# Rebalancing of the PSUM banks in node_relations (input transpose and residual projection) and of the order of its VectorE stages

A Trainium2 kernel in raw Bass, reviewed for correctness before it was run.

## The reference

~~~python
import numpy as np
import jax
import jax.numpy as jnp
def _softmax(x, axis=-1):
    return jax.nn.softmax(x, axis=axis)
def _gelu(x):
    return jax.nn.gelu(x, approximate=True)
def _silu(x):
    return jax.nn.silu(x)
def _sigmoid(x):
    return jax.nn.sigmoid(x)
def _layernorm(x, axis=-1, eps=1e-05):
    m = jnp.mean(x, axis=axis, keepdims=True)
    v = jnp.var(x, axis=axis, keepdims=True)
    return (x - m) / jnp.sqrt(v + eps)
def _scatter_add(tgt, idx, src, axis=0):
    return tgt.at[idx].add(src)
def _segment_sum(src, seg, n):
    return jax.ops.segment_sum(src, seg, n)
kernel_name = 'mk_gnn_resnorm_d4_gnn_r32_83a416'
def setup_inputs(seed: int=0):
    np.random.seed(seed)
    _w = jnp.asarray
    def _rec_inputs():
        import jax
        import jax.numpy as jnp
        _gk = jax.random.key(seed)
        x = -0.000202 + 1 * jax.random.normal(jax.random.fold_in(_gk, 1), (50000, 128), jnp.float32)
        src = jax.random.randint(jax.random.fold_in(_gk, 2), (50000,), 0, 50000, jnp.int32)
        dst = jnp.minimum((50000 * jax.random.uniform(jax.random.fold_in(_gk, 3), (50000,)) ** 2.0).astype(jnp.int32), 49999)
        _o = jnp.argsort(dst, stable=True)
        src = src[_o]
        dst = dst[_o]
        edge_attr_64 = 0.000167468 + 1.0002 * jax.random.normal(jax.random.fold_in(_gk, 13), (50000, 64), jnp.float32)
        edge_type_100 = jax.random.randint(jax.random.fold_in(_gk, 15), (50000,), 0, 100, jnp.int32)
        return (x, src, dst, edge_attr_64, edge_type_100)
    x, src, dst, edge_attr_64, edge_type_100 = _rec_inputs()
    def _L0_gnn_setup():
        import jax, jax.numpy as jnp
        import numpy as np
        N_NODES = 50000
        N_EDGES = 25000
        IN_CH = 128
        OUT_CH = 128
        key = jax.random.key(seed)
        k1, k2, k3, k4 = jax.random.split(key, 4)
        x = jax.random.normal(k1, (N_NODES, IN_CH), dtype=jnp.float32)
        edge_index = jax.random.randint(k2, (2, N_EDGES), 0, N_NODES, dtype=jnp.int64)
        lim = 1.0 / np.sqrt(2 * IN_CH)
        W = jax.random.uniform(k3, (OUT_CH, 2 * IN_CH), dtype=jnp.float32, minval=-lim, maxval=lim)
        b = jax.random.uniform(k4, (OUT_CH,), dtype=jnp.float32, minval=-lim, maxval=lim)
        return {'x': x, 'edge_index': edge_index, 'W': W, 'b': b}
    _L0_gnn_all = _L0_gnn_setup()
    _L0_gnn_in = {k: v for k, v in _L0_gnn_all.items() if k in ('W', 'b')}
    del _L0_gnn_all
    def _L1_gnn_setup():
        import jax, jax.numpy as jnp
        import numpy as np
        N = 3125
        E = 20000
        WIDTH = 128
        NUM_FEATURES = 64
        def _linear_relu(h, W, b):
            return jax.nn.relu(h @ W + b)
        key = jax.random.key(seed)
        k = jax.random.split(key, 8)
        x = jax.random.normal(k[0], (N, WIDTH), dtype=jnp.float32)
        e = jax.random.randint(k[1], (2, E), 0, N, dtype=jnp.int32)
        e_feat = jax.random.normal(k[2], (E, NUM_FEATURES), dtype=jnp.float32)
        s_e = 1.0 / np.sqrt(WIDTH + NUM_FEATURES)
        s_m = 1.0 / np.sqrt(2 * WIDTH)
        W_edge = jax.random.uniform(k[3], (WIDTH + NUM_FEATURES, WIDTH), jnp.float32, -s_e, s_e)
        b_edge = jax.random.uniform(k[4], (WIDTH,), jnp.float32, -s_e, s_e)
        W_mlp = jax.random.uniform(k[5], (2 * WIDTH, WIDTH), jnp.float32, -s_m, s_m)
        b_mlp = jax.random.uniform(k[6], (WIDTH,), jnp.float32, -s_m, s_m)
        return {'x': x, 'e': e, 'e_feat': e_feat, 'W_edge': W_edge, 'b_edge': b_edge, 'W_mlp': W_mlp, 'b_mlp': b_mlp}
    _L1_gnn_all = _L1_gnn_setup()
    _L1_gnn_in = {k: v for k, v in _L1_gnn_all.items() if k in ('W_edge', 'b_edge', 'W_mlp', 'b_mlp')}
    del _L1_gnn_all
    def _L2_gnn_setup():
        import jax, jax.numpy as jnp
        import numpy as np
        N_NODES = 50000
        N_EDGES = 25000
        IN_DIM = 128
        OUT_DIM = 128
        NUM_RELS = 100
        NUM_BASES = 4
        key = jax.random.key(seed)
        ks = jax.random.split(key, 8)
        h = jax.random.normal(ks[0], (N_NODES, IN_DIM), dtype=jnp.float32)
        norm = jax.random.uniform(ks[1], (N_NODES, 1), dtype=jnp.float32)
        src = jax.random.randint(ks[2], (N_EDGES,), 0, N_NODES, dtype=jnp.int32)
        dst = jax.random.randint(ks[3], (N_EDGES,), 0, N_NODES, dtype=jnp.int32)
        rel_type = jax.random.randint(ks[4], (N_EDGES,), 0, NUM_RELS, dtype=jnp.int32)
        basis_weights = jax.random.normal(ks[5], (NUM_BASES, IN_DIM, OUT_DIM), dtype=jnp.float32) * (2.0 / np.sqrt(IN_DIM + OUT_DIM))
        coefficients = jax.random.normal(ks[6], (NUM_RELS, NUM_BASES), dtype=jnp.float32) * (1.0 / np.sqrt(NUM_RELS + NUM_BASES))
        loop_weight = jax.random.normal(ks[7], (IN_DIM, OUT_DIM), dtype=jnp.float32) * (2.0 / np.sqrt(IN_DIM + OUT_DIM))
        return {'h': h, 'norm': norm, 'src': src, 'dst': dst, 'rel_type': rel_type, 'basis_weights': basis_weights, 'coefficients': coefficients, 'loop_weight': loop_weight}
    _L2_gnn_all = _L2_gnn_setup()
    _L2_gnn_in = {k: v for k, v in _L2_gnn_all.items() if k in ('basis_weights', 'coefficients', 'loop_weight')}
    del _L2_gnn_all
    def _L3_gnn_setup():
        import jax, jax.numpy as jnp
        import numpy as np
        N, E, IN, H, C = (50000, 25000, 128, 4, 32)
        HC = H * C
        EPS = 1e-05
        NEG_SLOPE = 0.2
        def _bn(z, gamma, beta):
            mu = z.mean(0)
            var = z.var(0)
            return (z - mu) * jax.lax.rsqrt(var + EPS) * gamma + beta
        def _ln(z, gamma, beta):
            mu = z.mean(-1, keepdims=True)
            var = z.var(-1, keepdims=True)
            return (z - mu) * jax.lax.rsqrt(var + EPS) * gamma + beta
        key = jax.random.key(seed)
        ks = jax.random.split(key, 12)
        s = 1.0 / np.sqrt(IN)
        return {'x': jax.random.normal(ks[0], (N, IN), jnp.float32), 'edge_index': jax.random.randint(ks[1], (2, E), 0, N, jnp.int64), 'W': jax.random.normal(ks[2], (IN, HC), jnp.float32) * s, 'att_src': jax.random.normal(ks[3], (H, C), jnp.float32) * s, 'att_dst': jax.random.normal(ks[4], (H, C), jnp.float32) * s, 'bias': jnp.zeros((HC,), jnp.float32), 'bn_gamma': jnp.ones((HC,), jnp.float32), 'bn_beta': jnp.zeros((HC,), jnp.float32), 'ln_gamma': jnp.ones((HC,), jnp.float32), 'ln_beta': jnp.zeros((HC,), jnp.float32), 'res_W': jax.random.normal(ks[5], (IN, HC), jnp.float32) * s, 'res_b': jnp.zeros((HC,), jnp.float32), 'bnres_gamma': jnp.ones((HC,), jnp.float32), 'bnres_beta': jnp.zeros((HC,), jnp.float32)}
    _L3_gnn_all = _L3_gnn_setup()
    _L3_gnn_in = {k: v for k, v in _L3_gnn_all.items() if k in ('W', 'att_src', 'att_dst', 'bias', 'bn_gamma', 'bn_beta', 'ln_gamma', 'ln_beta', 'res_W', 'res_b', 'bnres_gamma', 'bnres_beta')}
    del _L3_gnn_all
    return {'x': x, 'src': src, 'dst': dst, 'edge_attr_64': edge_attr_64, 'edge_type_100': edge_type_100, 'L0_gnn_W': _L0_gnn_in['W'], 'L0_gnn_b': _L0_gnn_in['b'], 'L1_gnn_W_edge': _L1_gnn_in['W_edge'], 'L1_gnn_b_edge': _L1_gnn_in['b_edge'], 'L1_gnn_W_mlp': _L1_gnn_in['W_mlp'], 'L1_gnn_b_mlp': _L1_gnn_in['b_mlp'], 'L2_gnn_basis_weights': _L2_gnn_in['basis_weights'], 'L2_gnn_coefficients': _L2_gnn_in['coefficients'], 'L2_gnn_loop_weight': _L2_gnn_in['loop_weight'], 'L3_gnn_W': _L3_gnn_in['W'], 'L3_gnn_att_src': _L3_gnn_in['att_src'], 'L3_gnn_att_dst': _L3_gnn_in['att_dst'], 'L3_gnn_bias': _L3_gnn_in['bias'], 'L3_gnn_bn_gamma': _L3_gnn_in['bn_gamma'], 'L3_gnn_bn_beta': _L3_gnn_in['bn_beta'], 'L3_gnn_ln_gamma': _L3_gnn_in['ln_gamma'], 'L3_gnn_ln_beta': _L3_gnn_in['ln_beta'], 'L3_gnn_res_W': _L3_gnn_in['res_W'], 'L3_gnn_res_b': _L3_gnn_in['res_b'], 'L3_gnn_bnres_gamma': _L3_gnn_in['bnres_gamma'], 'L3_gnn_bnres_beta': _L3_gnn_in['bnres_beta']}
def reference(x, src, dst, edge_attr_64, edge_type_100, L0_gnn_W, L0_gnn_b, L1_gnn_W_edge, L1_gnn_b_edge, L1_gnn_W_mlp, L1_gnn_b_mlp, L2_gnn_basis_weights, L2_gnn_coefficients, L2_gnn_loop_weight, L3_gnn_W, L3_gnn_att_src, L3_gnn_att_dst, L3_gnn_bias, L3_gnn_bn_gamma, L3_gnn_bn_beta, L3_gnn_ln_gamma, L3_gnn_ln_beta, L3_gnn_res_W, L3_gnn_res_b, L3_gnn_bnres_gamma, L3_gnn_bnres_beta):
    import jax
    import jax.numpy as jnp
    def _L0_gnn_ref(x, edge_index, W, b):
        import jax, jax.numpy as jnp
        import numpy as np
        N_NODES = 50000
        N_EDGES = 25000
        IN_CH = 128
        OUT_CH = 128
        src, dst = (edge_index[0], edge_index[1])
        n = x.shape[0]
        neigh = jax.ops.segment_sum(x[src], dst, num_segments=n)
        deg = jax.ops.segment_sum(jnp.ones((dst.shape[0],), dtype=x.dtype), dst, num_segments=n)
        neigh = neigh / jnp.maximum(deg, 1.0)[:, None]
        h = jnp.concatenate([x, neigh], axis=-1)
        out = h @ W.T + b
        norm = jnp.linalg.norm(out, axis=-1, keepdims=True)
        return out / jnp.maximum(norm, 1e-12)
    def _L1_gnn_ref(x, e, e_feat, W_edge, b_edge, W_mlp, b_mlp):
        import jax, jax.numpy as jnp
        import numpy as np
        N = 3125
        E = 20000
        WIDTH = 128
        NUM_FEATURES = 64
        def _linear_relu(h, W, b):
            return jax.nn.relu(h @ W + b)
        src, dst = (e[0], e[1])
        diffs = x[dst] - x[src]
        ef = diffs + _linear_relu(jnp.concatenate([diffs, e_feat], axis=1), W_edge, b_edge)
        maxes = jax.ops.segment_max(ef, dst, num_segments=x.shape[0])
        maxes = jnp.where(jnp.isneginf(maxes), 0.0, maxes)
        return x + _linear_relu(jnp.concatenate([x, maxes], axis=1), W_mlp, b_mlp)
    def _L2_gnn_ref(h, norm, src, dst, rel_type, basis_weights, coefficients, loop_weight):
        import jax, jax.numpy as jnp
        import numpy as np
        N_NODES = 50000
        N_EDGES = 25000
        IN_DIM = 128
        OUT_DIM = 128
        NUM_RELS = 100
        NUM_BASES = 4
        n_nodes = h.shape[0]
        num_bases = basis_weights.shape[0]
        loop_message = h @ loop_weight
        hb = jnp.einsum('ni,bio->bno', h, basis_weights)
        c_e = coefficients[rel_type]
        msg = c_e[:, 0, None] * hb[0][src]
        for b in range(1, num_bases):
            msg = msg + c_e[:, b, None] * hb[b][src]
        agg = jax.ops.segment_sum(msg, dst, num_segments=n_nodes)
        node_repr = agg * norm
        node_repr = node_repr + loop_message
        return jax.nn.relu(node_repr)
    def _L3_gnn_ref(x, edge_index, W, att_src, att_dst, bias, bn_gamma, bn_beta, ln_gamma, ln_beta, res_W, res_b, bnres_gamma, bnres_beta):
        import jax, jax.numpy as jnp
        import numpy as np
        N, E, IN, H, C = (50000, 25000, 128, 4, 32)
        HC = H * C
        EPS = 1e-05
        NEG_SLOPE = 0.2
        def _bn(z, gamma, beta):
            mu = z.mean(0)
            var = z.var(0)
            return (z - mu) * jax.lax.rsqrt(var + EPS) * gamma + beta
        def _ln(z, gamma, beta):
            mu = z.mean(-1, keepdims=True)
            var = z.var(-1, keepdims=True)
            return (z - mu) * jax.lax.rsqrt(var + EPS) * gamma + beta
        n = x.shape[0]
        loops = jnp.tile(jnp.arange(n, dtype=edge_index.dtype), (2, 1))
        ei = jnp.concatenate([edge_index, loops], axis=1)
        src, dst = (ei[0], ei[1])
        h = (x @ W).reshape(n, H, C)
        a_src = (h * att_src).sum(-1)
        a_dst = (h * att_dst).sum(-1)
        alpha = a_src[src] + a_dst[dst]
        alpha = jnp.where(alpha >= 0, alpha, NEG_SLOPE * alpha)
        m = jax.ops.segment_max(alpha, dst, num_segments=n)
        ex = jnp.exp(alpha - m[dst])
        denom = jax.ops.segment_sum(ex, dst, num_segments=n)
        alpha = ex / denom[dst]
        msg = h[src] * alpha[..., None]
        out = jax.ops.segment_sum(msg, dst, num_segments=n).reshape(n, HC) + bias
        out = _bn(out, bn_gamma, bn_beta)
        out = _ln(out, ln_gamma, ln_beta)
        identity = _bn(x @ res_W + res_b, bnres_gamma, bnres_beta)
        return jax.nn.relu(out + identity)
    edge_index = jnp.stack([src, dst])
    deg = jnp.maximum(jax.ops.segment_sum(jnp.ones(dst.shape, jnp.float32), dst, num_segments=50000), 1.0)
    deg_isqrt = deg ** (-0.5)
    x = _layernorm(x + _L0_gnn_ref(x, edge_index, L0_gnn_W, L0_gnn_b), axis=-1)
    x = _layernorm(x + _L1_gnn_ref(x, edge_index, edge_attr_64, L1_gnn_W_edge, L1_gnn_b_edge, L1_gnn_W_mlp, L1_gnn_b_mlp), axis=-1)
    x = _layernorm(x + _L2_gnn_ref(x, deg_isqrt[:, None], src, dst, edge_type_100, L2_gnn_basis_weights, L2_gnn_coefficients, L2_gnn_loop_weight), axis=-1)
    x = _layernorm(x + _L3_gnn_ref(x, edge_index, L3_gnn_W, L3_gnn_att_src, L3_gnn_att_dst, L3_gnn_bias, L3_gnn_bn_gamma, L3_gnn_bn_beta, L3_gnn_ln_gamma, L3_gnn_ln_beta, L3_gnn_res_W, L3_gnn_res_b, L3_gnn_bnres_gamma, L3_gnn_bnres_beta), axis=-1)
    return x
_drawn_inputs = setup_inputs
def setup_inputs(seed=0):
    import zlib
    import numpy as np
    out = dict(_drawn_inputs(seed))
    spreads = {'L3_gnn_bias': (0.0, 0.8),
     'L3_gnn_bn_gamma': (1.0, 0.2),
     'L3_gnn_bn_beta': (0.0, 0.1),
     'L3_gnn_ln_gamma': (1.0, 0.2),
     'L3_gnn_ln_beta': (0.0, 0.1),
     'L3_gnn_res_b': (0.0, 0.8),
     'L3_gnn_bnres_gamma': (1.0, 0.2),
     'L3_gnn_bnres_beta': (0.0, 0.1)}
    factors = {'L0_gnn_b': 8.0, 'L1_gnn_b_edge': 8.0, 'L1_gnn_b_mlp': 4.044}
    for name, (base, spread) in spreads.items():
        noise = np.random.default_rng([zlib.crc32(name.encode()), seed]).standard_normal(out[name].shape)
        drawn = base * np.exp(spread * noise) if base else spread * noise
        out[name] = jnp.asarray(drawn.astype(out[name].dtype))
    for name, factor in factors.items():
        out[name] = (out[name] * factor).astype(out[name].dtype)
    return out
~~~

## The kernel before

This version passed the check below.

Parts that the change does not touch are left out, as marked.

~~~python
import concourse.bass as bass
from concourse import mybir
from contextlib import ExitStack
N = 50000
F = 128
P = 128
K = 4
CH = P * K
NCH = -(-N // CH)
NP = NCH * CH
LAST = N - (NCH - 1) * CH
LO = 512
HI = NP // LO
H = 4
HC = F // H
W3 = F + 2 * H
NREL = 100
NBASE = 4
EF = 64
SLOTS = 8
EPS = 1e-5
BIG = 1e38
# ... lines 23 to 26 left out
ALU = mybir.AluOpType
ACT = mybir.ActivationFunctionType
AX = mybir.AxisListType
# ... lines 30 to 48 left out
class Room:
# ... lines 50 to 52 left out
    def sb(self, name, shape, dt=fp32):
        return self.ctx.enter_context(self.nc.sbuf_tensor(f"{self.tag}_{name}", shape, dt))
    def ps(self, name, shape=(P, 512)):
        return self.ctx.enter_context(self.nc.psum_tensor(f"{self.tag}_ps_{name}", list(shape), fp32))
    def sem(self, name):
        self.used.append(self.nc.alloc_semaphore(f"{self.tag}_{name}"))
# ... lines 59 to 75 left out
def prepare(nc, D, S):
    with ExitStack() as ctx:
# ... lines 78 to 129 left out
        def _(pool):
# ... lines 131 to 135 left out
            pool.memset(S["eps"][:, :], EPS).then_inc(s_id, 1)
            pool.memset(S["ident"][:, :], 0.0).then_inc(s_id, 1)
            pool.wait_ge(s_id, 5)
            pool.affine_select(out=S["ident"][:, :], in_=S["ident"][:, :], compare_op=ALU.not_equal, fill=1.0,
# ... lines 140 to 149 left out
def edge_sum_rows(nc, D, S):
    with ExitStack() as ctx:
# ... lines 152 to 281 left out
        def _(act):
            def leave(c, q, u):
                act.wait_ge(s_back, c + 1)
                if reused(c, SLOTS):
                    act.wait_ge(s_store[u], 16 * q)
                act.activation(out[:, u, :], ps_out[u % 2][:, :], ACT.Copy).then_inc(s_out, 1)
            run_chunks(act, (leave, 0))
def row_stats(dve, x, stats):
# ... lines 290 to 302 left out
def node_mean(nc, D, S):
    with ExitStack() as ctx:
# ... lines 305 to 389 left out
        def _(pe):
# ... lines 391 to 394 left out
            def turn(c, q, u):
# ... lines 396 to 398 left out
                if reused(c, 2):
                    pe.wait_ge(s_T, c - 1)
                for k in range(K):
                    pe.transpose(ps_x[u % 2][:, k * P:(k + 1) * P], x[:, u, k * F:(k + 1) * F], S["ident"][:, :])
# ... lines 403 to 406 left out
            def multiply(c, q, u):
                pe.wait_ge(s_T, c + 1)
                if reused(c, 2):
                    pe.wait_ge(s_y, c - 1)
# ... lines 411 to 418 left out
        def _(act):
            act.wait_ge(s_wps, 1)
            act.activation(wt[:, :], ps_x[0][:, 0:2 * F], ACT.Copy).then_inc(s_wt, 1)
            def copy(c, q, u):
                act.wait_ge(s_turned, c + 1)
                if reused(c, 2):
                    act.wait_ge(s_mm, c - 1)
                act.activation(xT[:, u % 2, :], ps_x[u % 2][:, :], ACT.Copy)
                act.activation(mT[:, u % 2, :], ps_m[u % 2][:, :], ACT.Copy).then_inc(s_T, 1)
            def squares(c, q, u):
                act.wait_ge(s_mm, c + 1)
# ... lines 430 to 445 left out
        def _(dve):
            def invert(c, q, u):
                dve.wait_ge(s_deg[u], 16 * (q + 1))
                if reused(c, SLOTS):
# ... lines 450 to 463 left out
            def norm_inverse(c, q, u):
                dve.wait_ge(s_rn, 2 * c + 1)
                dve.reciprocal(rn[:, u, :], nrm[:, u, :]).then_inc(s_rn, 1)
            def inverse(c, q, u):
                dve.wait_ge(s_sd, c + 1)
                dve.reciprocal(rs[:, u, :], sd[:, u, :]).then_inc(s_rs, 1)
            def residual(c, q, u):
                dve.wait_ge(s_rn, 2 * c + 2)
                if reused(c, SLOTS):
# ... lines 473 to 476 left out
                ins.then_inc(s_y, 1)
            def shifts(c, q, u):
                dve.wait_ge(s_rs, c + 1)
                dve.scalar_tensor_tensor(shift[:, u, :], mv[:, u, :, 0], -1.0, rs[:, u, :], ALU.mult, ALU.mult).then_inc(s_shift, 1)
# ... lines 481 to 488 left out
def edge_max(nc, D, S):
    with ExitStack() as ctx:
# ... lines 491 to 609 left out
        def _(pe):
            pe.wait_ge(s_w, 64)
            def turn(c, q, u):
                pe.wait_ge(s_feat[u], 16 * (q + 1))
                pe.wait_ge(s_diff, c + 1)
                if reused(c, 2):
                    pe.wait_ge(s_T, c - 1)
                bank = ps_d[u % 2][:, :].rearrange("f (p k) -> f k p", k=K)
                for k in range(K):
# ... lines 619 to 623 left out
            def multiply(c, q, u):
                pe.wait_ge(s_T, c + 1)
                if reused(c, 2):
                    pe.wait_ge(s_hid, c - 1)
# ... lines 628 to 647 left out
        def _(act):
            act.wait_ge(s_w, 64)
            def copy(c, q, u):
# ... lines 651 to 655 left out
                act.activation(fT[:, u % 2, :], ps_f[u % 2][0:EF, :], ACT.Copy)
                act.activation(dT[:, u, :], ps_d[u % 2][:, :], ACT.Copy).then_inc(s_T, 1)
            def hidden(c, q, u):
                act.wait_ge(s_mm, c + 1)
# ... lines 660 to 662 left out
            def leave(c, q, u):
                act.wait_ge(s_back, c + 1)
                if reused(c, SLOTS):
                    act.wait_ge(s_store[u], 16 * q)
                act.activation(out[:, u, :], ps_o[:, :], ACT.Copy).then_inc(s_out, 1)
            def leave_coef(c, q, u):
                act.wait_ge(s_coef, c + 1)
                if reused(c, SLOTS):
                    act.wait_ge(s_coef_store[u], 16 * q)
                act.activation(edge_coef[:, u, :], ps_c[:, 0:K * NBASE], ACT.Copy).then_inc(s_coef_out, 1)
            run_chunks(act, (copy, 0), (hidden, 1), (leave, 2), (leave_coef, 2))
def node_mlp(nc, D, S):
    with ExitStack() as ctx:
# ... lines 676 to 741 left out
        def _(pe):
            pe.wait_ge(s_w, 48)
            def turn(c, q, u):
                pe.wait_ge(s_x[u], 16 * (q + 1))
                if reused(c, 2):
                    pe.wait_ge(s_T, c - 1)
                for k in range(K):
                    pe.transpose(ps_x[u % 2][:, k * P:(k + 1) * P], x[:, u, k * F:(k + 1) * F], S["ident"][:, :])
                pe.wait_ge(s_agg[u], 16 * K * (q + 1))
                for k in range(K):
                    ins = pe.transpose(ps_m[u % 2][:, k * P:(k + 1) * P], agg[:, u, k * F:(k + 1) * F], S["ident"][:, :])
                ins.then_inc(s_turned, 1)
            def multiply(c, q, u):
                pe.wait_ge(s_T, c + 1)
                if reused(c, 2):
                    pe.wait_ge(s_hid, c - 1)
                for k in range(K):
                    o = ps_o[u % 2][:, k * F:(k + 1) * F]
                    pe.matmul(o, xT[:, u % 2, k * P:(k + 1) * P], w[:, 0:F], start=True, stop=False)
                    pe.matmul(o, mT[:, u % 2, k * P:(k + 1) * P], w[:, F:2 * F], start=False, stop=False)
                    ins = pe.matmul(o, S["ones"][0:1, 0:P], b[0:1, :], start=False, stop=True)
# ... lines 763 to 765 left out
        def _(act):
            def copy(c, q, u):
                act.wait_ge(s_turned, c + 1)
                if reused(c, 2):
                    act.wait_ge(s_mm, c - 1)
                act.activation(xT[:, u % 2, :], ps_x[u % 2][:, :], ACT.Copy)
                act.activation(mT[:, u % 2, :], ps_m[u % 2][:, :], ACT.Copy).then_inc(s_T, 1)
            def hidden(c, q, u):
                act.wait_ge(s_mm, c + 1)
# ... lines 775 to 782 left out
        def _(dve):
            def residual(c, q, u):
                dve.wait_ge(s_hid, c + 1)
                dve.wait_ge(s_x[u], 16 * (q + 1))
# ... lines 787 to 790 left out
            def moments(c, q, u):
                dve.wait_ge(s_st, c + 1)
                row_moments(dve, stats[:, u, :], mv[:, u, :, :]).then_inc(s_mv, 1)
            def inverse(c, q, u):
                dve.wait_ge(s_sd, c + 1)
                dve.reciprocal(rs[:, u, :], sd[:, u, :]).then_inc(s_rs, 1)
            def normalise(c, q, u):
# ... lines 798 to 803 left out
                ins.then_inc(s_out, 1)
            run_chunks(dve, (residual, 2), (inverse, 3), (statistics, 2), (normalise, 3), (moments, 2))
def edge_relations(nc, D, S):
    with ExitStack() as ctx:
# ... lines 808 to 812 left out
        src = r.sb("src", [P, SLOTS, CH])
        xT = r.sb("xT", [P, 2, CH])
        part = r.sb("part", [P, NBASE - 1, CH])
        msg = r.sb("msg", [P, 2, CH])
        run = r.sb("run", [P, SLOTS, CH])
        out = r.sb("out", [P, SLOTS, CH])
        ps_x = r.ps("x")
        ps_y = [r.ps(f"y{k}") for k in range(K)]
        ps_m = [r.ps(f"m{i}") for i in range(2)]
# ... lines 822 to 828 left out
        s_turned = r.sem("turned")
        s_T = r.sem("T")
        s_mm = r.sem("mm")
        s_first = r.sem("first")
# ... lines 833 to 874 left out
        def _(pe):
            pe.wait_ge(s_w, 16 * NBASE)
            def turn(c, q, u):
                pe.wait_ge(s_src[u], 16 * K * (q + 1))
                if reused(c, 1):
                    pe.wait_ge(s_T, c)
                for k in range(K):
                    ins = pe.transpose(ps_x[:, k * P:(k + 1) * P], src[:, u, k * F:(k + 1) * F], S["ident"][:, :])
                ins.then_inc(s_turned, 1)
            def multiply(c, q, u):
                pe.wait_ge(s_T, c + 1)
                for k in range(K):
                    if reused(c, 1):
                        pe.wait_ge(s_msg, K * (c - 1) + k + 1)
                    pe.matmul(ps_y[k][:, :], xT[:, u % 2, k * P:(k + 1) * P], basis[:, :], start=True, stop=True).then_inc(s_mm, 1)
            def turn_message(c, q, u):
                pe.wait_ge(s_msg, K * (c + 1))
                if reused(c, 2):
                    pe.wait_ge(s_scan, c - 1)
                bank = ps_m[u % 2][:, :].rearrange("f (p k) -> f k p", k=K)
                for k in range(K):
                    ins = pe.transpose(bank[:, k, :], msg[:, u % 2, k * F:(k + 1) * F], S["ident"][:, :])
                ins.then_inc(s_mT, 1)
            def back(c, q, u):
# ... lines 899 to 902 left out
                for k in range(K):
                    ins = pe.transpose(ps_o[:, k * F:(k + 1) * F], cols[:, k, :], S["ident"][:, :])
                ins.then_inc(s_back, 1)
            run_chunks(pe, (turn, 0), (multiply, 1), (turn_message, 2), (back, 4))
        @block.scalar
        def _(act):
            def copy(c, q, u):
                act.wait_ge(s_turned, c + 1)
                if reused(c, 2):
                    act.wait_ge(s_mm, K * (c - 1))
                act.activation(xT[:, u % 2, :], ps_x[:, :], ACT.Copy).then_inc(s_T, 1)
            def first(c, q, u):
                act.wait_ge(s_coef[u], 16 * (q + 1))
                for k in range(K):
                    act.wait_ge(s_mm, K * c + k + 1)
                    if reused(c, 1):
                        act.wait_ge(s_part, 2 * K * (c - 1) + 2 * (k // 2) * 2 + k % 2 + 1)
                    act.activation(part[:, 0, k * F:(k + 1) * F], ps_y[k][:, 0:F], ACT.Copy,
                                   scale=coef[:, u, k * NBASE:k * NBASE + 1]).then_inc(s_first, 1)
            def leave(c, q, u):
                act.wait_ge(s_back, c + 1)
                if reused(c, SLOTS):
                    act.wait_ge(s_store[u], 16 * q)
                act.activation(out[:, u, :], ps_o[:, :], ACT.Copy).then_inc(s_out, 1)
            run_chunks(act, (copy, 0), (first, 1), (leave, 4))
        @block.vector
        def _(dve):
            def combine(c, q, u):
                for pair in range(K // 2):
                    for b in range(1, NBASE):
                        for k in (2 * pair, 2 * pair + 1):
                            if b == 1:
                                dve.wait_ge(s_first, K * c + k + 1)
                            else:
                                dve.wait_ge(s_part, 2 * K * c + 4 * pair + 2 * (b - 2) + k % 2 + 1)
                            if b == NBASE - 1 and k == 0 and reused(c, 2):
                                dve.wait_ge(s_mT, c - 1)
                            f = slice(k * F, (k + 1) * F)
                            into = msg[:, u % 2, f] if b == NBASE - 1 else part[:, b, f]
                            ins = dve.scalar_tensor_tensor(into, ps_y[k][:, b * F:(b + 1) * F],
                                                           coef[:, u, k * NBASE + b:k * NBASE + b + 1],
                                                           part[:, b - 1, f], ALU.mult, ALU.add)
                            ins.then_inc(s_msg if b == NBASE - 1 else s_part, 1)
            def scan(c, q, u):
                dve.wait_ge(s_mT, c + 1)
                dve.wait_ge(s_keep[u], 16 * (q + 1))
                if reused(c, SLOTS):
                    dve.wait_ge(s_back, c - SLOTS + 1)
                carry = 0.0
                if reused(c, 1):
                    dve.wait_ge(s_scan, c)
                    carry = run[:, (u - 1) % SLOTS, CH - 1:CH]
                dve.tensor_tensor_scan(run[:, u, :], keep[:, u, :], ps_m[u % 2][:, :], carry, ALU.mult, ALU.add).then_inc(s_scan, 1)
            run_chunks(dve, (combine, 1), (scan, 3))
def node_relations(nc, D, S):
    with ExitStack() as ctx:
        r = Room(nc, ctx, "n2")
        loop = r.sb("loop", [P, F])
        w = r.sb("w", [P, F])
        wT = r.sb("wT", [P, F])
        att = r.sb("att", [P, 2])
        heads = r.sb("heads", [P, 2 * H])
        wcat = r.sb("wcat", [P, W3])
        idx = r.sb("idx", [P, SLOTS, K], i32)
        deg = r.sb("deg", [P, SLOTS, K])
        sdeg = r.sb("sdeg", [P, SLOTS, K])
        rdeg = r.sb("rdeg", [P, SLOTS, K])
        agg = r.sb("agg", [P, SLOTS, CH])
        x = r.sb("x", [P, SLOTS, CH])
        xT = r.sb("xT", [P, 2, CH])
        pre = r.sb("pre", [P, 2, CH])
        y = r.sb("y", [P, SLOTS, CH])
        stats = r.sb("stats", [P, SLOTS, K * 6])
        mv = r.sb("mv", [P, SLOTS, K, 2])
        sd = r.sb("sd", [P, SLOTS, K])
        rs = r.sb("rs", [P, SLOTS, K])
        shift = r.sb("shift", [P, SLOTS, K])
        out = r.sb("out", [P, SLOTS, CH])
        oT = r.sb("oT", [P, 4, CH])
        tab = r.sb("tab", [P, SLOTS, K * W3])
        ps_x = [r.ps(f"x{i}") for i in range(2)]
        ps_o = [r.ps(f"o{i}") for i in range(2)]
        ps_y = r.ps("y")
        ps_h = [r.ps(f"h{i}") for i in range(2)]
        ps_r = r.ps("r")
        s_w = r.sem("w")
        s_heads = r.sem("heads")
        s_wps = r.sem("wps")
        s_wT = r.sem("wT")
        s_wps2 = r.sem("wps2")
        s_wcat = r.sem("wcat")
        s_idx = r.sems("idx")
        s_x = r.sems("x")
        s_deg = r.sems("deg")
        s_agg = r.sems("agg")
        s_store = r.sems("store")
        s_tab_store = r.sems("tab_store")
        s_sdeg = r.sem("sdeg")
        s_rdeg = r.sem("rdeg")
        s_turned = r.sem("turned")
        s_T = r.sem("T")
        s_mm = r.sem("mm")
        s_pre = r.sem("pre")
        s_y = r.sem("y")
        s_st = r.sem("st")
        s_mv = r.sem("mv")
        s_sd = r.sem("sd")
        s_rs = r.sem("rs")
        s_shift = r.sem("shift")
        s_out = r.sem("out")
        s_yturned = r.sem("yturned")
        s_yT = r.sem("yT")
        s_tab = r.sem("tab")
        s_tabbed = r.sem("tabbed")
        s_res = r.sem("res")
        s_rst = r.sem("rst")
        ctx.callback(r.close)
        block = ctx.enter_context(nc.Block())
        @block.sync
        def _(sp):
            sp.dma_start(loop[:, :], D["L2_gnn_loop_weight"]).then_inc(s_w, 16)
            sp.dma_start(w[:, :], D["L3_gnn_W"]).then_inc(s_w, 16)
            sp.dma_start(S["res_w"][:, :], D["L3_gnn_res_W"]).then_inc(s_w, 16)
            sp.dma_start(att[:, 0:1], D["L3_gnn_att_src"].rearrange("h c -> (h c)").unsqueeze(1)).then_inc(s_w, 16)
            sp.dma_start(att[:, 1:2], D["L3_gnn_att_dst"].rearrange("h c -> (h c)").unsqueeze(1)).then_inc(s_w, 16)
            def load_idx(c, q, u):
                if reused(c, SLOTS):
                    sp.wait_ge(s_agg[u], 16 * K * q)
                sp.nop(nofuse=True)
                sp.dma_start(idx[:, u, :], vec(D["last"], c)).then_inc(s_idx[u], 16)
            def load_x(c, q, u):
                if reused(c, SLOTS):
                    sp.wait_ge(s_y, c - SLOTS + 1)
                sp.nop(nofuse=True)
                sp.dma_start(x[:, u, :], rows(D["x2"], c)).then_inc(s_x[u], 16)
                if reused(c, SLOTS):
                    sp.wait_ge(s_sdeg, c - SLOTS + 1)
                sp.nop(nofuse=True)
                sp.dma_start(deg[:, u, :], vec(D["deg"], c)).then_inc(s_deg[u], 16)
            def store(c, q, u):
                sp.wait_ge(s_out, c + 1)
                sp.nop(nofuse=True)
                sp.dma_start(rows(D["x3"], c), out[:, u, :]).then_inc(s_store[u], 16)
            def store_table(c, q, u):
                sp.wait_ge(s_tabbed, 2 * (c + 1))
                sp.nop(nofuse=True)
                sp.dma_start(rows(D["table"], c), tab[:, u, :]).then_inc(s_tab_store[u], 16)
                four = tab[:, u, :].rearrange("p (k f) -> p k f", k=K)[:, :, F + H:W3]
                sp.dma_start(rows(D["a_dst"], c).rearrange("p (k h) -> p k h", k=K), four).then_inc(s_tab_store[u], 16)
            run_chunks(sp, (load_idx, 0), (load_x, 0), (store, 9), (store_table, 11))
            for u in range(SLOTS):
                sp.wait_ge(s_store[u], 16 * len(range(u, NCH, SLOTS)))
                sp.wait_ge(s_tab_store[u], 32 * len(range(u, NCH, SLOTS)))
        @block.gpsimd
        def _(pool):
            def fetch(c, q, u):
                pool.wait_ge(s_idx[u], 16 * (q + 1))
                if reused(c, SLOTS):
                    pool.wait_ge(s_pre, c - SLOTS + 1)
                gather(pool, s_agg[u], agg[:, u, :], F, D["agg"], idx[:, u, :])
            run_chunks(pool, (fetch, 0))
        @block.tensor
        def _(pe):
            pe.wait_ge(s_w, 80)
            pe.transpose(ps_h[0][:, 0:P], w[:, :], S["ident"][:, :]).then_inc(s_wps, 1)
            pe.wait_ge(s_wT, 1)
            pe.wait_ge(s_heads, 2)
            pe.matmul(ps_h[1][:, 0:2 * H], wT[:, :], heads[:, :], start=True, stop=True).then_inc(s_wps2, 1)
            def turn(c, q, u):
                pe.wait_ge(s_x[u], 16 * (q + 1))
                if reused(c, 2):
                    pe.wait_ge(s_T, c - 1)
                for k in range(K):
                    ins = pe.transpose(ps_x[u % 2][:, k * P:(k + 1) * P], x[:, u, k * F:(k + 1) * F], S["ident"][:, :])
                ins.then_inc(s_turned, 1)
            def multiply(c, q, u):
                pe.wait_ge(s_T, c + 1)
                if reused(c, 2):
                    pe.wait_ge(s_pre, c - 1)
                for k in range(K):
                    ins = pe.matmul(ps_o[u % 2][:, k * F:(k + 1) * F], xT[:, u % 2, k * P:(k + 1) * P], loop[:, :],
                                    start=True, stop=True)
                ins.then_inc(s_mm, 1)
            def turn_out(c, q, u):
                pe.wait_ge(s_out, c + 1)
                if reused(c, 1):
                    pe.wait_ge(s_yT, c)
                for k in range(K):
                    ins = pe.transpose(ps_y[:, k * P:(k + 1) * P], out[:, u, k * F:(k + 1) * F], S["ident"][:, :])
                ins.then_inc(s_yturned, 1)
            def table(c, q, u):
                pe.wait_ge(s_yT, c + 1)
                if not reused(c, 1):
                    pe.wait_ge(s_wcat, 2)
                for half in range(2):
                    if reused(c, 1):
                        pe.wait_ge(s_tabbed, 2 * c - 1 + half)
                    for k in (2 * half, 2 * half + 1):
                        ins = pe.matmul(ps_h[half][:, (k % 2) * W3:(k % 2 + 1) * W3], oT[:, u % 4, k * P:(k + 1) * P],
                                        wcat[:, :], start=True, stop=True)
                    ins.then_inc(s_tab, 1)
            def project(c, q, u):
                pe.wait_ge(s_yT, c + 1)
                if reused(c, 1):
                    pe.wait_ge(s_rst, c)
                pe.matmul(ps_r[:, :], S["res_w"][:, :], oT[:, u % 4, :], start=True, stop=True).then_inc(s_res, 1)
            run_chunks(pe, (turn, 0), (multiply, 1), (turn_out, 7), (table, 8), (project, 9))
        @block.scalar
        def _(act):
            act.wait_ge(s_wps, 1)
            act.activation(wT[:, :], ps_h[0][:, 0:P], ACT.Copy).then_inc(s_wT, 1)
            act.wait_ge(s_w, 80)
            act.activation(wcat[:, 0:F], w[:, :], ACT.Copy).then_inc(s_wcat, 1)
            act.wait_ge(s_wps2, 1)
            act.activation(wcat[:, F:W3], ps_h[1][:, 0:2 * H], ACT.Copy).then_inc(s_wcat, 1)
            def root(c, q, u):
                act.wait_ge(s_deg[u], 16 * (q + 1))
                if reused(c, SLOTS):
                    act.wait_ge(s_rdeg, c - SLOTS + 1)
                act.activation(sdeg[:, u, :], deg[:, u, :], ACT.Sqrt).then_inc(s_sdeg, 1)
            def copy(c, q, u):
                act.wait_ge(s_turned, c + 1)
                if reused(c, 2):
                    act.wait_ge(s_mm, c - 1)
                act.activation(xT[:, u % 2, :], ps_x[u % 2][:, :], ACT.Copy).then_inc(s_T, 1)
            def deviation(c, q, u):
                act.wait_ge(s_mv, c + 1)
                act.activation(sd[:, u, :], mv[:, u, :, 1], ACT.Sqrt, bias=S["eps"][:, 0:1]).then_inc(s_sd, 1)
            def copy_out(c, q, u):
                act.wait_ge(s_yturned, c + 1)
                if reused(c, 4):
                    act.wait_ge(s_tab, 2 * (c - 3))
                    act.wait_ge(s_res, c - 3)
                act.activation(oT[:, u % 4, :], ps_y[:, :], ACT.Copy).then_inc(s_yT, 1)
            def copy_table(c, q, u):
                if reused(c, SLOTS):
                    act.wait_ge(s_tab_store[u], 32 * q)
                for half in range(2):
                    act.wait_ge(s_tab, 2 * c + 1 + half)
                    act.activation(tab[:, u, half * 2 * W3:(half + 1) * 2 * W3], ps_h[half][:, 0:2 * W3],
                                   ACT.Copy).then_inc(s_tabbed, 1)
            def normalise(c, q, u):
                act.wait_ge(s_shift, c + 1)
                if reused(c, SLOTS):
                    act.wait_ge(s_store[u], 16 * q)
                    act.wait_ge(s_yturned, c - SLOTS + 1)
                row_affine(act, out[:, u, :], y[:, u, :], rs[:, u, :], shift[:, u, :]).then_inc(s_out, 1)
            run_chunks(act, (deviation, 4), (root, 0), (copy, 0), (copy_out, 7), (normalise, 6), (copy_table, 8))
        @block.vector
        def _(dve):
            dve.wait_ge(s_w, 80)
            for j in range(2):
                dve.tensor_scalar(heads[:, j * H:(j + 1) * H], S["head"][:, :], att[:, j:j + 1], None, ALU.mult).then_inc(s_heads, 1)
            def invert(c, q, u):
                dve.wait_ge(s_sdeg, c + 1)
                if reused(c, SLOTS):
                    dve.wait_ge(s_pre, c - SLOTS + 1)
                dve.reciprocal(rdeg[:, u, :], sdeg[:, u, :]).then_inc(s_rdeg, 1)
            def residual(c, q, u):
                dve.wait_ge(s_mm, c + 1)
                dve.wait_ge(s_rdeg, c + 1)
                dve.wait_ge(s_agg[u], 16 * K * (q + 1))
                for k in range(K):
                    f = slice(k * F, (k + 1) * F)
                    ins = dve.scalar_tensor_tensor(pre[:, u % 2, f], agg[:, u, f], rdeg[:, u, k:k + 1], ps_o[u % 2][:, f], ALU.mult, ALU.add)
                ins.then_inc(s_pre, 1)
            def inverse(c, q, u):
                dve.wait_ge(s_sd, c + 1)
                dve.reciprocal(rs[:, u, :], sd[:, u, :]).then_inc(s_rs, 1)
            def relu_add(c, q, u):
                dve.wait_ge(s_pre, c + 1)
                if reused(c, SLOTS):
                    dve.wait_ge(s_out, c - SLOTS + 1)
                dve.scalar_tensor_tensor(y[:, u, :], pre[:, u % 2, :], 0.0, x[:, u, :], ALU.max, ALU.add).then_inc(s_y, 1)
            def shifts(c, q, u):
                dve.wait_ge(s_rs, c + 1)
                dve.scalar_tensor_tensor(shift[:, u, :], mv[:, u, :, 0], -1.0, rs[:, u, :], ALU.mult, ALU.mult).then_inc(s_shift, 1)
            def row_statistics(c, q, u):
                dve.wait_ge(s_y, c + 1)
                row_stats(dve, y[:, u, :], stats[:, u, :]).then_inc(s_st, 1)
            def moments(c, q, u):
                dve.wait_ge(s_st, c + 1)
                row_moments(dve, stats[:, u, :], mv[:, u, :, :]).then_inc(s_mv, 1)
            def statistics(c, q, u):
                dve.wait_ge(s_res, c + 1)
                short = isinstance(c, int) and c == NCH - 1
                seen = ps_r[:, :].rearrange("f (k p) -> f k p", k=K)[:, :, 0:LAST // K] if short else ps_r[:, :]
                dve.nop(nofuse=True)
                dve.bn_stats(S["res_stats"][:, bass.ds(c * 6, 6)], seen).then_inc(s_rst, 1)
            run_chunks(dve, (invert, 0), (inverse, 5), (residual, 2), (shifts, 5), (row_statistics, 3), (relu_add, 2),
                       (moments, 3), (statistics, 10))
def edge_attention(nc, D, S):
    with ExitStack() as ctx:
        r = Room(nc, ctx, "e3")
        idx = r.sb("idx", [P, SLOTS, 2 * K], i32)
        gate = r.sb("gate", [P, SLOTS, CH], bf16)
        src = r.sb("src", [P, SLOTS, K * W3])
        dst = r.sb("dst", [P, SLOTS, K * H])
        lin = r.sb("lin", [P, 2, K, H])
        logit = r.sb("logit", [P, 2, K, H])
        wide = r.sb("wide", [P, 2, K, F])
        top = r.sb("top", [P, SLOTS, 1 + CH])
        moved = r.sb("moved", [P, 2, CH])
        decay = r.sb("decay", [P, 2, 2, CH])
        grow = r.sb("grow", [P, 2, 2, CH])
        wrow = r.sb("wrow", [P, 2, CH])
        den = r.sb("den", [P, SLOTS, CH])
        num = r.sb("num", [P, SLOTS, CH])
        out = r.sb("out", [P, SLOTS, K * W3])
        ps_h = [r.ps(f"h{i}") for i in range(2)]
        ps_a = [r.ps(f"a{i}") for i in range(2)]
        ps_o = [r.ps(f"o{i}") for i in range(2)]
        ps_d = [r.ps(f"d{i}") for i in range(2)]
        s_idx = r.sems("idx")
        s_gate = r.sems("gate")
        s_rows = r.sems("rows")
        s_store = r.sems("store")
        s_first = r.sem("first")
        s_lin = r.sem("lin")
        s_logit = r.sem("logit")
        s_wide = r.sem("wide")
        s_turned = r.sem("turned")
        s_top = r.sem("top")
        s_moved = r.sem("moved")
        s_diff = r.sem("diff")
        s_exp = r.sem("exp")
        s_wrow = r.sem("wrow")
        s_scan = r.sem("scan")
        s_back = r.sem("back")
        s_out = r.sem("out")
        ctx.callback(r.close)
        block = ctx.enter_context(nc.Block())
        @block.sync
        def _(sp):
            def load_idx(c, q, u):
# ... lines 1238 to 1306 left out
        def _(pe):
            def turn(c, q, u):
                pe.wait_ge(s_wide, c + 1)
                if reused(c, 2):
                    pe.wait_ge(s_wrow, c - 1)
                    pe.wait_ge(s_diff, c - 1)
                bank = ps_h[u % 2][:, :].rearrange("f (p k) -> f k p", k=K)
                for k in range(K):
                    pe.transpose(bank[:, k, :], src[:, u, k * W3:k * W3 + F], S["ident"][:, :])
                bank = ps_a[u % 2][:, :].rearrange("f (p k) -> f k p", k=K)
                for k in range(K):
                    ins = pe.transpose(bank[:, k, :], wide[:, u % 2, k, :], S["ident"][:, :])
                ins.then_inc(s_turned, 1)
            def back(c, q, u):
# ... lines 1321 to 1324 left out
                for k in range(K):
                    pe.transpose(ps_o[u % 2][:, k * F:(k + 1) * F], cols[:, k, :], S["ident"][:, :])
                cols = [t.rearrange("f (p k) -> f k p", k=K) for t in (den[:, u, :], top[:, u, 1:CH + 1])]
                for k in range(K):
# ... lines 1329 to 1334 left out
        def _(act):
            def widen(c, q, u):
# ... lines 1337 to 1340 left out
                act.activation(wide[:, u % 2, :, :].rearrange("p k (h c) -> p (k h) c", h=H),
                               flat.unsqueeze(2).to_broadcast([P, K * H, HC]), ACT.Copy).then_inc(s_wide, 1)
            def exponentials(c, q, u):
                act.wait_ge(s_diff, c + 1)
# ... lines 1345 to 1348 left out
            def leave(c, q, u):
# ... lines 1350 to 1352 left out
                row = out[:, u, :].rearrange("p (k f) -> p k f", k=K)
                act.activation(row[:, :, 0:F], ps_o[u % 2][:, :].rearrange("p (k f) -> p k f", k=K), ACT.Copy)
                act.activation(row[:, :, F:W3], ps_d[u % 2][:, 0:K * 2 * H].rearrange("p (k f) -> p k f", k=K),
                               ACT.Copy).then_inc(s_out, 1)
            run_chunks(act, (widen, 0), (exponentials, 1), (leave, 3))
def node_attention(nc, D, S):
    with ExitStack() as ctx:
# ... lines 1360 to 1415 left out
        def _(dve):
# ... lines 1417 to 1455 left out
            def statistics(c, q, u):
# ... lines 1457 to 1459 left out
                dve.nop(nofuse=True)
                dve.bn_stats(S["gat_stats"][:, bass.ds(c * 6, 6)], seen).then_inc(s_stats, 1)
            run_chunks(dve, (exponents, 0), (weigh, 1), (statistics, 3))
        @block.scalar
# ... lines 1464 to 1488 left out
def finish(nc, D, S):
    with ExitStack() as ctx:
        r = Room(nc, ctx, "fin")
        NC = 7
        cols = r.sb("cols", [P, NC])
        GAM, BET, LG, LB, RB, RG, RBET = range(NC)
# ... lines 1495 to 1572 left out
        def _(pool):
            pool.wait_ge(s_ready, 1)
            def gamma(c, q, u):
# ... lines 1576 to 1578 left out
                pool.tensor_tensor(zg[:, u % 2, :], zn[:, u % 2, :], gamma_row[:, :], ALU.mult).then_inc(s_zg, 1)
            def residual(c, q, u):
                pool.wait_ge(s_relu, c + 1)
                if reused(c, SLOTS):
# ... lines 1583 to 1586 left out
        def _(dve):
# ... lines 1588 to 1607 left out
            for j in range(3):
                dve.tensor_scalar(diag[:, j, :], S["ident"][:, :], vecs[:, 2 + j:3 + j], None, ALU.mult).then_inc(s_diag, 1)
            dve.wait_ge(s_row, 1)
            dve.tensor_copy(gamma_row[:, :], ps_i[0][:, :]).then_inc(s_ready, 1)
            dve.wait_ge(s_row, 3)
            dve.tensor_tensor(wres[:, :], S["res_w"][:, :], ps_x[0][:, 0:F], ALU.mult).then_inc(s_ready, 1)
            dve.tensor_copy(tres[:, :], ps_x[1][0:1, 0:F]).then_inc(s_ready, 1)
            def first_stats(c, q, u):
                dve.wait_ge(s_z, c + 1)
# ... lines 1617 to 1652 left out
        def _(act):
# ... lines 1654 to 1666 left out
            def copy(c, q, u):
                act.wait_ge(s_turned, c + 1)
                if reused(c, 2):
                    act.wait_ge(s_mm, c - 1)
                act.activation(xT[:, u % 2, :], ps_x[u % 2][:, :], ACT.Copy).then_inc(s_T, 1)
            def normalise(c, q, u):
                act.wait_ge(s_shift, c + 1)
# ... lines 1674 to 1683 left out
        def _(pe):
# ... lines 1685 to 1688 left out
            for j in range(2):
                pe.wait_ge(s_diag, 2 + j)
                pe.matmul(ps_x[j][:, 0:F], S["ones"][:, 0:P], diag[:, 1 + j, :], start=True, stop=True).then_inc(s_row, 1)
            pe.wait_ge(s_ready, 3)
            def turn_z(c, q, u):
# ... lines 1694 to 1699 left out
            def turn(c, q, u):
                pe.wait_ge(s_x[u], 16 * (q + 1))
                if reused(c, 2):
                    pe.wait_ge(s_T, c - 1)
                for k in range(K):
                    ins = pe.transpose(ps_x[u % 2][:, k * P:(k + 1) * P], x[:, u, k * F:(k + 1) * F], S["ident"][:, :])
                ins.then_inc(s_turned, 1)
            def multiply(c, q, u):
                pe.wait_ge(s_T, c + 1)
                if reused(c, 2):
                    pe.wait_ge(s_sum, c - 1)
# ... lines 1711 to 1716 left out
SCRATCH = [("keep", (NP,), bf16), ("gate", (NP,), bf16), ("rel", (NP,), bf16), ("last", (NP,), i32), ("deg", (NP,), fp32),
# ... lines 1718 to 1721 left out
def build(nc, D):
    with ExitStack() as ctx:
        r = Room(nc, ctx, "all")
        S = {"iota": r.sb("iota", [P, LO], fp16), "iota_p": r.sb("iota_p", [P, 1]), "ones": r.sb("ones", [P, LO]),
# ... lines 1726 to 1740 left out
_FLOATS = ["L0_gnn_W", "L0_gnn_b", "L1_gnn_W_edge", "L1_gnn_b_edge", "L1_gnn_W_mlp", "L1_gnn_b_mlp",
# ... lines 1742 to 1744 left out
def kernel(**inputs):
# ... lines 1746 to 1760 left out
    D = {n: nc.dram_tensor(f"in_{n}", a.shape, mybir.dt.from_np(a.dtype), kind="ExternalInput").ap()
         for n, a in arrays.items()}
    D["x4"] = nc.dram_tensor("out_x4", (NP, F), fp32, kind="ExternalOutput").ap()
    for name, shape, dt in SCRATCH:
        D[name] = nc.dram_tensor(f"tmp_{name}", shape, dt, kind="Internal").ap()
# ... lines 1766 to 1769 left out
~~~

## The change

In `node_relations` the transposed input now passes through a single PSUM bank, and the freed bank double-buffers the residual projection. TensorE can then project chunk c while VectorE still takes the statistics of chunk c-1. VectorE also starts each trip with `inverse`, which is on the critical path of the layer norm, and runs `invert` one chunk later so that it does not stall on a square root of the same trip. The arithmetic stays the same.

~~~diff
--- before.py
+++ after.py
@@ -979,13 +979,13 @@
         shift = r.sb("shift", [P, SLOTS, K])
         out = r.sb("out", [P, SLOTS, CH])
         oT = r.sb("oT", [P, 4, CH])
         tab = r.sb("tab", [P, SLOTS, K * W3])
-        ps_x = [r.ps(f"x{i}") for i in range(2)]
+        ps_x = r.ps("x")
         ps_o = [r.ps(f"o{i}") for i in range(2)]
         ps_y = r.ps("y")
         ps_h = [r.ps(f"h{i}") for i in range(2)]
-        ps_r = r.ps("r")
+        ps_r = [r.ps(f"r{i}") for i in range(2)]
         s_w = r.sem("w")
         s_heads = r.sem("heads")
         s_wps = r.sem("wps")
         s_wT = r.sem("wT")
@@ -1069,12 +1069,12 @@
             pe.wait_ge(s_heads, 2)
             pe.matmul(ps_h[1][:, 0:2 * H], wT[:, :], heads[:, :], start=True, stop=True).then_inc(s_wps2, 1)
             def turn(c, q, u):
                 pe.wait_ge(s_x[u], 16 * (q + 1))
-                if reused(c, 2):
-                    pe.wait_ge(s_T, c - 1)
-                for k in range(K):
-                    ins = pe.transpose(ps_x[u % 2][:, k * P:(k + 1) * P], x[:, u, k * F:(k + 1) * F], S["ident"][:, :])
+                if reused(c, 1):
+                    pe.wait_ge(s_T, c)
+                for k in range(K):
+                    ins = pe.transpose(ps_x[:, k * P:(k + 1) * P], x[:, u, k * F:(k + 1) * F], S["ident"][:, :])
                 ins.then_inc(s_turned, 1)
             def multiply(c, q, u):
                 pe.wait_ge(s_T, c + 1)
                 if reused(c, 2):
@@ -1102,11 +1102,11 @@
                                         wcat[:, :], start=True, stop=True)
                     ins.then_inc(s_tab, 1)
             def project(c, q, u):
                 pe.wait_ge(s_yT, c + 1)
-                if reused(c, 1):
-                    pe.wait_ge(s_rst, c)
-                pe.matmul(ps_r[:, :], S["res_w"][:, :], oT[:, u % 4, :], start=True, stop=True).then_inc(s_res, 1)
+                if reused(c, 2):
+                    pe.wait_ge(s_rst, c - 1)
+                pe.matmul(ps_r[u % 2][:, :], S["res_w"][:, :], oT[:, u % 4, :], start=True, stop=True).then_inc(s_res, 1)
             run_chunks(pe, (turn, 0), (multiply, 1), (turn_out, 7), (table, 8), (project, 9))
         @block.scalar
         def _(act):
             act.wait_ge(s_wps, 1)
@@ -1123,9 +1123,9 @@
             def copy(c, q, u):
                 act.wait_ge(s_turned, c + 1)
                 if reused(c, 2):
                     act.wait_ge(s_mm, c - 1)
-                act.activation(xT[:, u % 2, :], ps_x[u % 2][:, :], ACT.Copy).then_inc(s_T, 1)
+                act.activation(xT[:, u % 2, :], ps_x[:, :], ACT.Copy).then_inc(s_T, 1)
             def deviation(c, q, u):
                 act.wait_ge(s_mv, c + 1)
                 act.activation(sd[:, u, :], mv[:, u, :, 1], ACT.Sqrt, bias=S["eps"][:, 0:1]).then_inc(s_sd, 1)
             def copy_out(c, q, u):
@@ -1185,12 +1185,13 @@
                 row_moments(dve, stats[:, u, :], mv[:, u, :, :]).then_inc(s_mv, 1)
             def statistics(c, q, u):
                 dve.wait_ge(s_res, c + 1)
                 short = isinstance(c, int) and c == NCH - 1
-                seen = ps_r[:, :].rearrange("f (k p) -> f k p", k=K)[:, :, 0:LAST // K] if short else ps_r[:, :]
+                bank = ps_r[u % 2][:, :]
+                seen = bank.rearrange("f (k p) -> f k p", k=K)[:, :, 0:LAST // K] if short else bank
                 dve.nop(nofuse=True)
                 dve.bn_stats(S["res_stats"][:, bass.ds(c * 6, 6)], seen).then_inc(s_rst, 1)
-            run_chunks(dve, (invert, 0), (inverse, 5), (residual, 2), (shifts, 5), (row_statistics, 3), (relu_add, 2),
+            run_chunks(dve, (inverse, 5), (invert, 1), (residual, 2), (shifts, 5), (row_statistics, 3), (relu_add, 2),
                        (moments, 3), (statistics, 10))
 def edge_attention(nc, D, S):
     with ExitStack() as ctx:
         r = Room(nc, ctx, "e3")
~~~

## The check

The check is the build for the chip, then a run in the instruction-level simulator with its race detector on. The run must end, and the outputs must be finite and agree with the reference within bounds. The ways it can end:

A. it passes
B. a data race: two accesses to the same memory (SBUF, PSUM or DRAM) that nothing orders, a PSUM bank conflict among them
C. a semaphore race: a wait that different increments can meet, or an increment or clear that is not ordered with a wait and can change what the wait sees
D. deadlock or hang: instructions wait on each other for ever, whether the build finds the cycle, the simulator stops, or the run times out
E. NaN or inf turns up in an output or on the way
F. wrong values: finite, but they differ from the reference by more than the check allows
G. a read of memory that was never written or still holds another tile's data, or an access out of bounds
H. the build refuses the kernel: no space, an operand or instruction that the hardware rules do not allow, or a check of the builder such as low-precision accumulation
I. the chip stops the program with an error

## The review, before the run

`run_chunks` is not shown. Its calls read as: in trip t, a stage with lag L handles chunk c = t - L, with u = c % 8.

**PSUM budget.** Before: x 2, o 2, y 1, h 2, r 1, which is eight banks. After: x 1, o 2, y 1, h 2, r 2, again eight. The prologue uses only `ps_h`. The sole users of `ps_x` (`turn`, `copy`) and of `ps_r` (`project`, `statistics`) were all rewritten, so no stale index remains.

**`ps_x`, one bank.** `turn(c)` writes it after `pe.wait_ge(s_T, c)`, which means copies 0 to c-1 have finished. `copy(c)` reads after `s_turned >= c + 1`. Write and read alternate strictly, so there is no overwrite and no bank collision. `xT` keeps two halves, and `copy(c)` still waits for `s_mm >= c - 1`, so `multiply(c-2)` has finished.

**`ps_r`, two banks.** `project(c)` writes bank c % 2 after `pe.wait_ge(s_rst, c - 1)`, so statistics 0 to c-2 are done, including the last reader of that bank. Chunks 0 and 1 need no wait, and `reused(c, 2)` skips exactly those. `statistics(c)` reads after `s_res >= c + 1`. The last chunk is 97, with u = 1, so both sides use bank 1. `LAST` is 336, so 84 columns per group, as before. `oT` reuse waits on `s_tab` and `s_res` and is unchanged.

**Deadlock.** This deserves the least trust, because a bank was removed and a stage moved.
- PE trip t: `turn(t)` needs the load of t and `copy(t-1)` from ACT trip t-1. `multiply(t-1)` needs `residual(t-3)` from DVE trip t-1. `turn_out(t-7)` needs `normalise(t-7)` and `copy_out(t-8)` from ACT trip t-1. `project(t-9)` needs `statistics(t-11)` from DVE trip t-1.
- ACT trip t: `deviation(t-4)` needs `moments(t-4)` from DVE trip t-1. `copy`, `copy_out` and `copy_table` need PE trip t. `normalise(t-6)` needs `shifts(t-6)` from DVE trip t-1.
- DVE trip t: `inverse(t-5)` and `invert(t-1)` need ACT trip t-1. `residual(t-2)` needs PE trip t-1 and `invert(t-2)` from DVE's own trip t-1. `statistics(t-10)` needs PE trip t-1.
- SP and Pool waits reach back to DVE trip t-6 or ACT trip t-3.

Within one trip the only cross-engine edges go SP to PE to ACT, and every other one goes to an earlier trip. There is no cycle, in the prologue or the tail either.

**Moved `invert`.** `residual(c)` still waits for `s_rdeg >= c + 1`. Rewriting `rdeg[u]` waits for `s_pre >= c - 7`. `root(c)` waits for `s_rdeg >= c - 7`, produced in DVE trip c-7. A stage list with smallest lag 1 already exists: `(combine, 1), (scan, 3)`.

**Orderings carried by other waits.**
- `pre` has two halves and `residual(c)` has no direct wait for `relu_add(c-2)`. `row_statistics(c-2)` waits for `s_y >= c - 1` in trip c+1, before `residual(c)` in trip c+2. The new order keeps this.
- `rs`, `shift` and `mv` are rewritten in DVE trips c+5, c+5 and c+3. `relu_add(c)` in trip c+2 has already waited for `s_out >= c - 7`, which covers their readers of chunk c-8.
- `sd` is rewritten after `s_mv >= c + 1`; by then DVE has waited for `s_rs` of c-8 in `shifts`.
- `x` is reloaded after `s_y`, which follows `s_mm`, `s_T` and `s_turned` of the old chunk.

**Semaphores.** `s_T`, `s_res`, `s_rst` and `s_rdeg` each have one incrementing engine and grow monotonically. DMA semaphores and their per-slot waits are untouched.

**Numerics and legality.** Transposes, matmuls and `bn_stats` see the same operands and shapes. One `project` output is 512 fp32, one bank, the limit in the Trainium skill's PSUM page ("PSUM — Partial Sum Buffer"). Each projection is its own start/stop group.

Chances: A 94%, B 2%, C 1%, D 1%, E 0.3%, F 0.7%, G 0.3%, H 0.5%, I 0.2%.

Forecast: A

## The result

The version passed the check.

## Which parts matter

Each of these was run through the same check:

- the change without its part at lines 1073 to 1076 (from `if reused(c, 2):`) of the kernel before: was refused by the build ("IndexError: too many indices for AP: access pattern is 1-dimensional, but 2 were indexed /   line 1109, in _: run_chunks(pe, (turn, 0), (multiply, 1), (turn_out, 7), (table, 8), (project, 9)) /   line 40, in run_chunks: steps(range(head * SLOTS))")
- the change without its part at lines 1127 to 1127 (from `act.activation(xT[:, u % 2, :], ps_x[u % 2][:, :], ACT.Copy).then_inc(`) of the kernel before: was refused by the build ("IndexError: too many indices for AP: access pattern is 1-dimensional, but 2 were indexed /   line 1150, in _: run_chunks(act, (deviation, 4), (root, 0), (copy, 0), (copy_out, 7), (normalise, 6), (copy_table, 8)) /   line 40, in run_chunks: steps(range(head * SLOTS))")

## Why

The version passed. Two buffers in `node_relations` exchanged depth, and in both the wait changed with the number of banks.

**`ps_x`, two banks to one.** TensorE writes it in `turn(c)` and ScalarE reads it in `copy(c)`. The new guard is `if reused(c, 1): pe.wait_ge(s_T, c)`. `s_T` rises once per copy, so the value c means that copies 0 to c-1 have finished. The reader waits for `act.wait_ge(s_turned, c + 1)`. The two therefore alternate strictly on the one bank.

The old guard, `s_T >= c - 1`, proved only that copy(c-2) was done. On one bank it would let `turn(c)` overwrite the bank during `copy(c-1)`. A guard of `c + 1` would be a cycle: `turn(c)` would wait for `copy(c)`, which waits for `turn(c)`. Neither was run.

**`ps_r`, one bank to two.** `project(c)` writes `ps_r[u % 2]` after `pe.wait_ge(s_rst, c - 1)`, so statistics 0 to c-2 are done. That covers the last reader of the same bank. `statistics(c)` reads `bank = ps_r[u % 2][:, :]` after `dve.wait_ge(s_res, c + 1)`. `SLOTS` is even, so u % 2 equals c % 2 across the wrap of u. The last chunk, 97, has u = 1, and both sides use bank 1. A different index on one side would break the pairing of data and semaphore (not run).

**Bank count.** `ps_x` 1, `ps_o` 2, `ps_y` 1, `ps_h` 2 and `ps_r` 2 make eight, as before. Keeping `ps_x` at two would have asked for nine (not run).

**Waiting between engines.** Taking the lags as trip offsets, `project(t-9)` in trip t needs `statistics(t-11)`, from VectorE's trip t-1. Before the change it needed `statistics(t-10)`, from VectorE's trip t itself. On the other side, `turn(t)` now needs `copy(t-1)` from ScalarE's trip t-1, one trip nearer than before. TensorE waits for nothing that ScalarE or VectorE does in the same trip, and those two wait on each other only for work of earlier trips, so no cycle closes.

**`invert` at lag 1.** `residual` stays at lag 2 and still waits for `s_rdeg >= c + 1`. `rdeg[:, u, :]` is rewritten only after `dve.wait_ge(s_pre, c - SLOTS + 1)`, that is, after `residual(c-8)`. Moving `invert` to lag 3 would put it one trip after the residual that waits for it. VectorE would then block on its own later instruction (not run).

**What the runs with a part left out settle.** Both were refused by the build with the same `IndexError`. With `ps_x` a single tensor, `ps_x[u % 2]` is already an access pattern of one dimension, and the second index is refused. They show that these two uses had to follow the new declaration.

They do not test the value in `pe.wait_ge(s_T, c)`, because the build stopped first. No run shown isolates the `ps_r` waits or the stage order. For those the argument is the counting above together with the pass. Whether the new arrangement is faster is not shown either.

## On a chip

The simulator pass gives no measurement of whether the second `ps_r` bank or the new VectorE order saves time on a chip. On silicon, two engines in one PSUM bank and quadrant at the same time raise an error instead of stalling (the Trainium skill, "PSUM — Partial Sum Buffer"). On `ps_x` and `ps_r` the code keeps them apart with `s_T`, `s_turned`, `s_res` and `s_rst`, each raised by the accessing instruction itself, but no chip run is shown.

## The review in hindsight

The forecast was right. The deciding steps were the two depth counts: `pe.wait_ge(s_T, c)` as the guard for one bank, and `pe.wait_ge(s_rst, c - 1)` as the guard for two. The trip-by-trip table then closed the deadlock question. The remark that "no stale index remains" is borne out for `ps_x` by the two runs with a part left out, in which a stale `ps_x[u % 2]` is refused by the build; no run shown tries a stale `ps_r`.

One sentence is too narrow: "Within one trip the only cross-engine edges go SP to PE to ACT". `root(t)` on ScalarE waits directly for `s_deg`, and `fetch(t)` on GpSimd waits for `s_idx`; both come from SP in the same trip. These edges also lead away from SP, so the conclusion that no cycle exists still holds.

The review lists the new waits but does not compare them with the old ones. The comparison shows where the change tightens the coupling (`turn` on `copy`) and where it loosens it (`project` on `statistics`).

## What to carry to other kernels

When a buffer goes from n banks to m, recheck the writer's wait: with the bank indexed by c % m, check that chunk c waits at least until every reader has finished its first c - m + 1 chunks. The first m chunks have no earlier chunk to wait for, but check whether something else used the bank before, as the prologue here does with `ps_h`. Check the declaration, the index on both sides and the wait value together. A leftover index was refused by the build in both runs here, but those runs say nothing about the wait value, so count that by hand. After moving a stage, recount which trip each waiter and its producer fall in.
